# A change to a kernel

A Trainium2 kernel in Tile for eight cores. Each change is traced through the code before it is run; then its result is given, and at the end why.

## The inputs

From the reference program:

~~~python
kernel_name = 'mk_prb_d2_jaxref_r8_97765e'
~~~

The reference program's inputs, by name, type and shape, before any split over the cores:

~~~text
L0_attn_x: bfloat16 [4, 1024, 128]
L0_attn_wq: bfloat16 [128, 128]
L0_attn_aq: bfloat16 [16, 128]
L0_attn_bq: bfloat16 [128, 16]
L0_attn_wk: bfloat16 [128, 128]
L0_attn_ak: bfloat16 [16, 128]
L0_attn_bk: bfloat16 [128, 16]
L0_attn_wv: bfloat16 [128, 128]
L0_attn_av: bfloat16 [16, 128]
L0_attn_bv: bfloat16 [128, 16]
L0_attn_wo: bfloat16 [128, 128]
L0_attn_ao: bfloat16 [16, 128]
L0_attn_bo: bfloat16 [128, 16]
L0_ffn_Wr: bfloat16 [128, 8]
L0_ffn_W1: bfloat16 [8, 128, 512]
L0_ffn_W2: bfloat16 [8, 512, 128]
L0_ffn_W3: bfloat16 [8, 128, 512]
L1_attn_W: bfloat16 [768, 128]
L1_attn_b: bfloat16 [768]
L1_attn_Wd: bfloat16 [128, 256]
L1_ffn_gate_w: bfloat16 [128, 8]
L1_ffn_gate_b: bfloat16 [8]
L1_ffn_w1: bfloat16 [8, 128, 512]
L1_ffn_b1: bfloat16 [8, 512]
L1_ffn_w2: bfloat16 [8, 512, 128]
L1_ffn_b2: bfloat16 [8, 128]
~~~

## The kernel

This version passes the check below. Parts that the changes do not touch are left out, as marked.

~~~python
import concourse.bass as bass
from concourse import mybir
from concourse.masks import make_identity
AF = mybir.ActivationFunctionType
ALU = mybir.AluOpType
BF = mybir.dt.bfloat16
F32 = mybir.dt.float32
U32 = mybir.dt.uint32
AX = mybir.AxisListType
ET = mybir.EngineType
GROUPS = [
    [(0, 0, 512)],
    [(1, 0, 448), (7, 448, 64)],
    [(2, 0, 384), (6, 384, 128)],
    [(3, 0, 320), (5, 320, 192)],
    [(4, 0, 256)],
]
def input_shard_spec():
    return {"L0_attn_x": (("core_a", "core_b"), None, None)}
def kernel(tc, ins, outs):
    nc = tc.nc
    V, S, G, T = nc.vector, nc.scalar, nc.gpsimd, nc.tensor
    with tc.sbuf_pool(name="cst", bufs=1) as cst, tc.sbuf_pool(name="wk", bufs=2) as wk:
        _body(tc, nc, V, S, G, T, cst, wk, ins, outs)
def _body(tc, nc, V, S, G, T, cst, wk, ins, outs):
    ins = {k: v[tuple(slice(None) for _ in v.shape)] for k, v in ins.items()}
    def sb(name, shape, dt=F32):
        return cst.tile(list(shape), dt, name=name)
# ... lines 29 to 42 left out
    def ld_w(i):
        n = "kqvo"[i]
        ld(out=w4[:, i, :], in_=ins["L0_attn_w" + n])
        ld(out=b4[:, i, :], in_=ins["L0_attn_b" + n])
        ld(out=a4[:, i, :], in_=ins["L0_attn_a" + n])
    def ld_w13(e, n):
        ld(out=W1[:, e:e + n], in_=ins["L0_ffn_W1"][e:e + n].rearrange("e d f -> d e f"))
        ld(out=W3[:, e:e + n], in_=ins["L0_ffn_W3"][e:e + n].rearrange("e d f -> d e f"))
# ... lines 51 to 75 left out
    id_f = sb("id_f", [128, 128])
    make_identity(nc, id_f[:])
    id_b = sb("id_b", [128, 128], BF)
# ... lines 79 to 81 left out
    G.affine_select(out=msk2[:], in_=msk2[:], pattern=[[64, 2], [1, 64]], compare_op=ALU.is_ge, fill=0.0, base=0, channel_multiplier=-1)
    iota8 = sb("iota8", [128, 8])
    G.iota(iota8[:], pattern=[[1, 8]], base=0, channel_multiplier=0, allow_small_or_imprecise_dtypes=True)
    ones_f = sb("ones_f", [128, 1])
    G.memset(ones_f[:], 1.0)
    perm = sb("perm", [128, 2, 128], BF)
    kmask = sb("kmask", [128, 4])
    msk = sb("msk", [128, 1, 64], BF)
    C = sb("C", [128, 2, 17])
    def ln_rs(mv, rs):
        V.tensor_scalar(out=rs, in0=mv, scalar1=1e-5, scalar2=None, op0=ALU.add)
        S.activation(rs, rs, AF.Ln)
        S.activation(rs, rs, AF.Exp, scale=-0.5)
    def ln_apply(eng, out, x, m, r):
        eng.tensor_scalar(out=out, in0=x, scalar1=m, scalar2=r, op0=ALU.subtract, op1=ALU.mult)
    def router(lg, x32, wr, name, bias=None, eps=False, use_tanh=False):
        l = sb(name + "l", [128, 4, 8])
        if bias is None:
# ... lines 100 to 107 left out
        V.tensor_tensor(out=ex[:], in0=mx[:], in1=mx[:, :, 0:1].broadcast_to([128, 4, 8]), op=ALU.subtract)
# ... lines 109 to 129 left out
        V.tensor_tensor(out=den[:], in0=ex[:, :, 0:1], in1=ex[:, :, 1:2], op=ALU.add)
# ... lines 131 to 136 left out
        V.tensor_tensor(out=w[:], in0=ex[:, :, 0:2], in1=den[:].broadcast_to([128, 4, 2]), op=ALU.mult)
        for k, t in ((0, cb), (1, cb2)):
            V.tensor_tensor(out=t[:], in0=t[:], in1=w[:, :, k:k + 1].broadcast_to([128, 4, 8]), op=ALU.mult)
        V.tensor_tensor(out=cb[:], in0=cb[:], in1=cb2[:], op=ALU.add)
        yield cb
    cbd = nc.dram_tensor("cbd", [8, 512], F32)
    with tc.manual_schedule(engines={ET.Activation, ET.PE, ET.DVE, ET.Pool, ET.SP}):
# ... lines 144 to 146 left out
        V.reduce_sum(out=kmask[:], in_=id_f[:].rearrange("p (i j d) -> p j i d", j=4, d=8), axis=AX.XY)
# ... lines 148 to 156 left out
        with tc.psum_pool(name="ps", bufs=1) as ps:
            def bank(name, shape=(128, 512), dt=F32):
                return ps.tile(list(shape), dt, name=name, tag="hg", bufs=3)
            def bank2(name, shape=(128, 2, 512), dt=F32):
                return ps.tile(list(shape), dt, name=name, tag="sc", bufs=2)
            def bankc(name, shape=(128, 512), dt=F32):
                return ps.tile(list(shape), dt, name=name, tag="cy")
            wmt = [bankc("wm")]
            def warm(n):
                for _ in range(n):
                    T.matmul(wmt[0][:, 0:128], lhsT=id_b[:], rhs=id_b[:], start=True, stop=True)
            bT = sb("bT", [16, 4, 128], BF)
            WT = sb("WT", [128, 4, 128], BF)
            fold_t = []
            def fold_a(lo, hi, ev):
                bt = bank("bt", (16, 4, 128), BF)
                fold_t.append(bt)
                for i in range(lo, hi):
                    T.transpose(bt[:, i, :], b4[:, i, :], id_b[:])
                ev(bT[:, lo:hi], bt[:, lo:hi])
            def fold_b(lo, hi, ev):
                wt = bank("wt", (128, 4, 128))
                for i in range(lo, hi):
                    T.matmul(wt[:, i, :], lhsT=w4[:, i, :], rhs=id_b[:], start=True, stop=False)
                    T.matmul(wt[:, i, :], lhsT=a4[:, i, :], rhs=bT[:, i, :], start=False, stop=True)
                ev(WT[:, lo:hi], wt[:, lo:hi])
            def s_16th(o, i):
                S.activation(o, i, AF.Copy, scale=1.0 / 16)
            def v_16th(o, i):
                V.tensor_scalar(out=o, in0=i, scalar1=1.0 / 16, scalar2=None, op0=ALU.mult)
            st = sb("st", [128, 8, 6])
            mva = sb("mva", [128, 8, 2])
            rsa = sb("rsa", [128, 8, 1])
            nmr = sb("nmr", [128, 8, 1])
            xna = sb("xna", [128, 8, 128], BF)
            xaT = sb("xaT", [128, 2, 512], BF)
            pta = [bank2("pta%d" % h, (128, 4, 128), BF) for h in range(2)]
            warm(16)
            fold_a(0, 2, lambda o, i: None)
            for h in range(2):
                lo, hi = 4 * h, 4 * h + 4
# ... lines 198 to 211 left out
            for c in range(2, 8):
                ln_apply(V, xna[:, c, :], x_all[:, c, :], mva[:, c, 0:1], rsa[:, c, :])
            for h in range(2):
                for c in range(4):
                    T.transpose(pta[h][:, c, :], xna[:, 4 * h + c, :], id_b[:])
                V.tensor_copy(xaT[:, h, :].rearrange("d (p c) -> d c p", c=4), pta[h][:])
                warm(3)
            xo16 = sb("xo16", [128, 512], BF)
            KT = sb("KT", [128, 1024], BF)
            KTm = sb("KTm", [128, 4, 1024], BF)
            def kview(t, h):
                return t.rearrange("d (m h r) -> d m h r", h=2, r=64)[:, :, h, :]
# ... lines 224 to 230 left out
            QT = sb("QT", [128, 512], BF)
# ... lines 232 to 235 left out
            V.tensor_copy(kview(KT[:], 1), pks[1])
            V.tensor_copy(xo16[:].unsqueeze(1), xaT[:, bass.ds(h_v, 1), :])
            xoc16 = sb("xoc16", [128, 4, 128], BF)
            xoc = xoc16[:].rearrange("d c p -> d (c p)")
            warm(6)
            steps = [(j, gi, i2) for j in range(4) for gi in range(5) for i2 in range(2)]
            NS = len(steps)
            sct, Pt, cur = {}, {}, {}
            def score(s):
                j, gi, i2 = steps[s]
                sc = bank2("scr")
                for kb, off, n in GROUPS[gi]:
                    for k in range(2):
                        i = 2 * i2 + k
                        T.matmul(sc[:, k, off:off + n], lhsT=KTm[32 * i:32 * i + 32, j, 128 * kb:128 * kb + 128], rhs=QT[32 * i:32 * i + 32, 512 - n:512], start=True, stop=True)
                sct[s] = sc
            def expo(s):
                j, gi, i2 = steps[s]
                if i2 == 0:
                    Pt[(j, gi)] = wk.tile([128, 4, 512], BF, name="P", tag="P", bufs=7)
                P = Pt[(j, gi)]
                wid = GROUPS[gi][-1][1] + GROUPS[gi][-1][2]
                S.activation(P[:, 2 * i2:2 * i2 + 2, 0:wid], sct.pop(s)[:, :, 0:wid], AF.Exp, bias=-25.0, scale=1.0 / 8.0 ** 0.5)
                if i2 == 1:
                    eng = V if s == NS - 1 else G
                    for kb, off, n in GROUPS[gi]:
                        eng.tensor_tensor(out=P[:, :, off:off + 64], in0=P[:, :, off:off + 64], in1=msk[:].broadcast_to([128, 4, 64]), op=ALU.mult)
            cds = []
            def pv_group(q):
                j, gi = divmod(q, 5)
                P = Pt.pop((j, gi))
                first, last = gi == 0 and j != 1, gi == 4 and j != 0
                if first:
                    cur["ctx"] = bankc("ctx")
                ctx = cur["ctx"]
                for kb, off, n in GROUPS[gi]:
                    for i in range(4):
                        T.matmul(ctx[32 * i:32 * i + 32, 512 - n:512], lhsT=vaug[:, kb, j, i, :], rhs=P[:, i, off:off + n], start=first, stop=last, skip_group_check=True)
                if last and j < 3:
                    cd = sb("cd%d" % (j // 2), [128, 512])
                    V.tensor_copy(cd[:], ctx[:])
                    cds.append(cd)
                elif last:
                    V.tensor_tensor(out=cds[1][:], in0=cds[1][:], in1=ctx[:], op=ALU.add)
            hts, acs, xcs, cBs = {}, {}, {}, {}
            def xc_load(e):
                cBs[e] = wk.tile([128, 512], F32, name="cB", tag="cB", bufs=4)
                nc.sync.dma_start(out=cBs[e][:], in_=cbd[e:e + 1, :].partition_broadcast(128).rearrange("p o l -> p (o l)"))
            def xc(e):
                xcs[e] = sb("xc%d" % e, [128, 512], BF)
                G.tensor_tensor(out=xcs[e][:], in0=xo32[:].rearrange("d c p -> d (c p)"), in1=cBs.pop(e)[:], op=ALU.mult)
                if e + 4 < 8:
                    xc_load(e + 4)
            def ffn_ph(b):
                e, f = divmod(b, 4)
                ph = bank("ph")
                T.matmul(ph[:], lhsT=W1[:, e, f::4], rhs=xoc, start=True, stop=True)
                t = wk.tile([128, 512], F32, name="t", tag="f32", bufs=3)
                S.activation(t[:], ph[:], AF.Tanh, scale=0.5)
                u = wk.tile([128, 512], F32, name="u", tag="uu", bufs=6)
                V.scalar_tensor_tensor(out=u[:], in0=t[:], scalar=1.0, in1=ph[:], op0=ALU.add, op1=ALU.mult)
                hts[b] = u
            def ffn_pg(b):
                e, f = divmod(b, 4)
                pg = bank("pg")
                T.matmul(pg[:], lhsT=W3[:, e, f::4], rhs=xcs[e][:], start=True, stop=True)
                ac = wk.tile([128, 512], BF, name="ac", tag="ac", bufs=18)
                V.tensor_tensor(out=ac[:], in0=hts.pop(b)[:], in1=pg[:], op=ALU.mult)
                acs[b] = ac
            def ffn_y(b, y, first, last):
                e, f = divmod(b, 4)
                ac = acs.pop(b)
                for c in range(4):
                    T.matmul(y[:, c, :], lhsT=ac[:, 128 * c:128 * c + 128], rhs=W2[:, e, f, :], start=first and c == 0, stop=last and c == 3, skip_group_check=True)
# ... lines 310 to 317 left out
            Wo = sb("Wo", [128, 2, 128], BF)
            y_sb = sb("y_sb", [128, 4, 128])
            cns, st8 = [], {}
            def own():
                V.tensor_copy(x_own[:], x_all[:, bass.ds(4 * h_v, 4), :])
                V.tensor_copy(mvo[:], mva[:, bass.ds(4 * h_v, 4), 0:1])
                V.tensor_copy(rso[:], rsa[:, bass.ds(4 * h_v, 4), :])
                for c in range(4):
                    ln_apply(V, xn[:, c, :], x_own[:, c, :], mvo[:, c, :], rso[:, c, :])
                V.tensor_copy(wr[:], wr_b[:])
                V.tensor_copy(xoc16[:], xo16[:].rearrange("d (p c) -> d c p", c=4))
            def own_T():
                pt = bank("pt", (128, 4, 128))
                for c in range(4):
                    T.transpose(pt[:, c, :], xn[:, c, :], id_f[:])
                V.tensor_copy(xo32[:], pt[:])
            def values(n):
                pv = bank("pv", (128, 4, 128))
                for k in range(4):
                    kb = 4 * n + k
                    for h in range(2):
                        T.matmul(pv[64 * h:64 * h + 64, k, :], lhsT=xaT[:, h, 64 * kb:64 * kb + 64], rhs=WT[:, 2, :], start=True, stop=True)
                pvr = pv[:].rearrange("p k (i j d) -> p k i j d", j=4, d=8)
                for j in range(4):
                    o = 16 * (j % 2)
                    V.tensor_copy(vaug[:, 4 * n:4 * n + 4, j, :, o:o + 8], pvr[:, :, :, j, :])
            def ktm(j):
                V.tensor_scalar(out=KTm[:, j, :], in0=KT[:], scalar1=kmask[:, j:j + 1], scalar2=None, op0=ALU.mult)
            def logits0(lo, hi):
                if lo == 0:
                    st8["lg"] = bank("lgt", (128, 4, 8))
                for c in range(lo, hi):
                    T.matmul(st8["lg"][:, c, :], lhsT=xo32[:, c, :], rhs=wr[:, 0, :], start=True, stop=True)
                if hi == 4:
                    st8["r"] = router(st8["lg"], xo32, wr[:, 0, :], "r0")
                    next(st8["r"])
            def load_u():
                for e in range(0, 8, 4):
                    ld(out=U1[:, e:e + 4], in_=ins["L1_ffn_w1"][e:e + 4].rearrange("e d f -> d e f"))
                    ld(out=U2[:, e:e + 4], in_=ins["L1_ffn_w2"][e:e + 4].rearrange("e (p b) d -> p e b d", b=4))
            def router_act():
                next(st8["r"])
            def router_end():
                st8["cb"] = next(st8["r"])
            def combine_bcast():
                cbT_p = bank("cbT_p", (8, 4, 128))
                for c in range(4):
                    T.transpose(cbT_p[:, c, :], st8["cb"][:, c, :], id_f[:])
                cbT0 = sb("cbT0", [8, 4, 128])
                V.tensor_scalar(out=cbT0[:], in0=cbT_p[:], scalar1=0.5, scalar2=None, op0=ALU.mult)
                nc.sync.dma_start(out=cbd[:, :], in_=cbT0[:].rearrange("e c p -> e (c p)"))
                for e in range(4):
                    xc_load(e)
            def l1_wg():
                wgp = bank("wgp", (128, 6, 128), BF)
                for k in range(6):
                    T.transpose(wgp[:, k, :], wg[:, k, :], id_b[:])
                V.tensor_copy(WgT[:], wgp[:])
            def l1_wd():
                wdp = bank("wdp", (128, 2, 128), BF)
                for k in range(2):
                    T.transpose(wdp[:, k, :], wd[:, 128 * k:128 * k + 128], id_b[:])
                V.tensor_scalar(out=WdT[:], in0=wdp[:], scalar1=0.5, scalar2=None, op0=ALU.mult)
            def out_weights():
                wop = bank("wop", (128, 2, 128))
                for k in range(2):
                    T.matmul(wop[:, k, :], lhsT=perm[:, k, :], rhs=WT[:, 3, :], start=True, stop=True)
                V.tensor_copy(Wo[:], wop[:])
            def norm_a(k):
                dt_ = bank("dt_", (128, 4, 8))
                for c in range(4):
                    T.matmul(dt_[:, c, :], lhsT=cds[k][:, c::4], rhs=id_f[:, 8::16], start=True, stop=True)
                rd = wk.tile([128, 4, 8], F32, name="rd", tag="rd")
                V.reciprocal(rd[:], dt_[:])
                st8["rd%d" % k] = dt_
                rdx = wk.tile([128, 4, 8, 16], F32, name="rdx", tag="f32", bufs=3)
                V.tensor_copy(rdx[:], rd[:].unsqueeze(3).broadcast_to([128, 4, 8, 16]))
                st8["rdx%d" % k] = rdx
            good = sb("good", [128, 2, 32])
            gsum = sb("gsum", [128, 1])
            nok = sb("nok", [1, 1], mybir.dt.int32)
            def check_a(k):
                d = st8["rd%d" % k][:].rearrange("p c e -> p (c e)")
                V.tensor_scalar(out=good[:, k, :], in0=d, scalar1=1e30, scalar2=None, op0=ALU.is_le)
                V.scalar_tensor_tensor(out=good[:, k, :], in0=d, scalar=1e-25, in1=good[:, k, :], op0=ALU.is_ge, op1=ALU.mult)
            def check_b():
                V.reduce_sum(out=gsum[:], in_=good[:].rearrange("p k e -> p (k e)"), axis=AX.X)
                cnt = bankc("cnt", (1, 1))
                T.matmul(cnt[:], lhsT=gsum[:], rhs=ones_f[:], start=True, stop=True)
                V.tensor_copy(nok[:], cnt[:])
                st8["n_ok"] = nc.values_load(nok[:], min_val=0, max_val=8192)
            def norm_b(k):
                rb = bank("rb")
                for c in range(4):
                    T.matmul(rb[:, 128 * c:128 * c + 128], lhsT=st8["rdx%d" % k][:, c].rearrange("p a r -> p (a r)"), rhs=id_f[:], start=True, stop=True)
                cn = sb("cn%d" % len(cns), [128, 4, 128], BF)
                V.tensor_tensor(out=cn[:], in0=cds[k][:].rearrange("k (p c) -> k c p", c=4), in1=rb[:].rearrange("k (c p) -> k c p", c=4), op=ALU.mult)
                cns.append(cn)
            def out_proj(k, y, last):
                for c in range(4):
                    T.matmul(y[:, c, :], lhsT=cns[k][:, c, :], rhs=Wo[:, k, :], start=False, stop=last and c == 3, skip_group_check=True)
            def l1_consts():
                V.tensor_scalar(out=bgh[:], in0=bg_b[:], scalar1=0.5, scalar2=None, op0=ALU.mult)
                V.tensor_scalar(out=bgp[:], in0=bg_b[:], scalar1=0.5, scalar2=None, op0=ALU.add)
                V.tensor_copy(gbf[:], gb_b[:])
                V.tensor_copy(b1f[:], b1_b[:])
                V.memset(C[:], 1.0)
            bgh = sb("bgh", [128, 6])
            bgp = sb("bgp", [128, 6])
            gbf = sb("gbf", [128, 8])
            b1f = sb("b1f", [128, 8, 4])
            fill = {
                1: [lambda: values(0)],
                2: [own_T, lambda: values(1)],
                3: [lambda: logits0(0, 2)],
                4: [lambda: logits0(2, 4)],
                5: [lambda: ktm(1)],
                6: [router_act, router_end],
                8: [combine_bcast],
                9: [load_u, lambda: ktm(2)],
                16: [lambda: ktm(3)],
                17: [lambda: fold_a(3, 4, v_16th)],
                18: [lambda: fold_b(3, 4, V.tensor_copy)],
                19: [out_weights],
                21: [l1_wg],
                22: [l1_wd],
                23: [l1_consts],
                26: [lambda: norm_a(0)],
                27: [lambda: check_a(0)],
                29: [lambda: norm_b(0)],
            }
            def exact_attention():
                one = bass.ds
                def pt_(shape, name):
                    return wk.tile(list(shape), F32, name=name, tag="P", bufs=7)
                qt2 = sb("qt2", [128, 2, 4])
                G.iota(qt2[:], pattern=[[64, 2], [256, 4]], base=0, channel_multiplier=1, allow_small_or_imprecise_dtypes=True)
                G.tensor_scalar(out=qt2[64:128], in0=qt2[64:128], scalar1=64.0, scalar2=None, op0=ALU.add)
                qt = sb("qt", [128, 4])
                V.tensor_copy(qt[:].unsqueeze(1), qt2[:, one(h_v, 1), :])
# ... lines 458 to 461 left out
                qk = wk.tile([128, 512], F32, name="qk", tag="cB", bufs=4)
# ... lines 463 to 466 left out
                mxf = mx[:].rearrange("q c j i -> q (c j) i")
                ma = pt_([128, 1024], "ma")
                ss = pt_([128, 1024], "ss")
                Qc = wk.tile([128, 128], BF, name="Qc", tag="ac", bufs=18)
                Kc = wk.tile([128, 1024], BF, name="Kc", tag="uu", bufs=6)
                with tc.For_i(0, 16) as qj:
                    qc, j = qj // 4, qj % 4
                    V.tensor_copy(Qc[:], QT[:, one(qc * 128, 128)])
                    V.tensor_copy(Kc[:].unsqueeze(1), KTm[:, one(j, 1), :])
                    V.tensor_scalar(out=ma[:], in0=kt[:], scalar1=qt[:, one(qc, 1)], scalar2=-1e30, op0=ALU.is_gt, op1=ALU.mult)
# ... lines 477 to 487 left out
                zz = wk.tile([128, 128], BF, name="zz", tag="ac", bufs=18)
                V.memset(zz[:], 0.0)
                Z = wk.tile([128, 4, 128], BF, name="Z", tag="ac", bufs=18)
                q2 = wk.tile([128, 512], BF, name="q2", tag="ac", bufs=18)
                k2 = wk.tile([128, 1024], BF, name="k2", tag="uu", bufs=6)
                ecd = pt_([128, 2, 512], "ecd")
                V.memset(ecd[:], 0.0)
                kk = wk.tile([128, 128], BF, name="kk", tag="ac", bufs=18)
                vv = wk.tile([128, 4, 32], BF, name="vv", tag="ac", bufs=18)
                keep = sb("keep", [128, 4])
                V.tensor_scalar(out=keep[:], in0=kmask[:], scalar1=-1.0, scalar2=1.0, op0=ALU.mult, op1=ALU.add)
                P = wk.tile([128, 4, 512], BF, name="P", tag="P", bufs=7)
                se = wk.tile([128, 512], F32, name="se", tag="f32", bufs=3)
                mk = wk.tile([128, 1, 512], BF, name="mk", tag="ac", bufs=18)
                with tc.For_i(0, 4) as j:
# ... lines 503 to 513 left out
                    with tc.For_i(0, 8) as kb:
# ... lines 515 to 523 left out
                        for i in range(4):
                            T.matmul(ctx[32 * i:32 * i + 32, :], lhsT=vv[:, i, :], rhs=P[:, i, :], start=False, stop=False, skip_group_check=True)
                    V.tensor_tensor(out=ecd[:, one(j // 2, 1), :], in0=ecd[:, one(j // 2, 1), :], in1=ctx[:].unsqueeze(1), op=ALU.add)
                for k in range(2):
                    V.tensor_copy(cds[k][:], ecd[:, k, :])
                    norm_a(k)
                    norm_b(k)
                for k in range(2):
                    for c in range(4):
                        T.matmul(yl[:, c, :], lhsT=cns[2 + k][:, c, :], rhs=Wo[:, k, :], start=k == 0 and c == 0, stop=k == 1 and c == 3, skip_group_check=True)
                V.tensor_tensor(out=yl[:], in0=yl[:], in1=ysv[:], op=ALU.add)
            F0, P0 = 9, 14
            PV = {4 + 2 * q: [q] for q in range(10)}
            PV.update({28: [10], 29: [11], 30: [12], 31: [13], 32: [14], 37: [15, 16], 38: [17], 39: [18]})
            WIN = ((23, 27, 2), (33, 36, 2))
            nb, ng, ny, win = 0, 0, 0, None
            fold_a(2, 3, v_16th)
            score(0)
            fold_b(2, 3, V.tensor_copy)
            own()
            for s in range(NS):
                if s + 1 < NS:
                    score(s + 1)
                expo(s)
                for f in fill.get(s, []):
                    f()
                if s < 4:
                    warm(6)
                if 12 <= s < 20:
                    xc(s - 12)
                if s >= F0 and nb < 32:
                    ffn_ph(nb)
                    nb += 1
                for q in PV.get(s, []):
                    pv_group(q)
                for n, (lo, hi, k) in enumerate(WIN):
                    if s == lo:
                        win = bankc("yw", (128, 4, 128))
                        first_y = ny
                    if lo <= s <= hi:
                        for i in range(k):
                            if ny < ng:
                                ffn_y(ny, win, ny == first_y, False)
                                ny += 1
                    if s == hi:
                        V.tensor_tensor(out=y_sb[:], in0=y_sb[:] if n else x_own[:], in1=win[:], op=ALU.add)
                if s >= P0:
                    for _ in range(2 if s % 3 == 2 else 1):
                        if ng < nb:
                            ffn_pg(ng)
                            ng += 1
            yl = bank2("yl", (128, 4, 128))
            for c in range(4):
                T.matmul(yl[:, c, :], lhsT=id_f[:], rhs=y_sb[:, c, :], start=c == 0, stop=False, skip_group_check=True)
            def ffn_step(k):
                nonlocal nb, ng, ny
                if nb < 32:
                    ffn_ph(nb)
                    nb += 1
                for _ in range(k):
                    if ny < ng:
                        ffn_y(ny, yl, False, False)
                        ny += 1
                if ng < nb:
                    ffn_pg(ng)
                    ng += 1
            pv_group(19)
            ffn_step(3)
            norm_a(1)
            check_a(1)
            ffn_step(4)
            norm_b(1)
            check_b()
            S.preload_act_table_set("natural_log_exp_and_others")
            while ny < 32:
                ffn_step(4)
            ysv = sb("ysv", [128, 4, 128])
            S.copy(ysv[:], yl[:])
            out_proj(0, yl, False)
            out_proj(1, yl, True)
            with tc.If(st8["n_ok"] < 8192):
                exact_attention()
            x1 = sb("x1", [128, 4, 128])
            st1 = sb("st1", [128, 4, 6])
            mv1 = sb("mv1", [128, 4, 2])
            rs1 = sb("rs1", [128, 4, 1])
            xn1 = sb("xn1", [128, 4, 128])
            for c in range(4):
                V.bn_stats(out=st1[:, c, :], in_=yl[:, c, :])
            for c in range(4):
                V.bn_aggr(out=mv1[:, c, :], in_=st1[:, c, :])
            ln_rs(mv1[:, :, 1:2], rs1[:])
            nm1 = sb("nm1", [128, 4, 1])
            V.scalar_tensor_tensor(out=nm1[:, 2:4], in0=mv1[:, 2:4, 0:1], scalar=-1.0, in1=rs1[:, 2:4], op0=ALU.mult, op1=ALU.mult)
            pt1 = bank("pt1", (128, 4, 128))
            for c in (0, 2, 1, 3):
                if c < 2:
                    ln_apply(V, xn1[:, c, :], yl[:, c, :], mv1[:, c, 0:1], rs1[:, c, :])
                else:
                    S.activation(xn1[:, c, :], yl[:, c, :], AF.Identity, bias=nm1[:, c, :], scale=rs1[:, c, :])
            S.preload_act_table_set("gelu_and_others")
            wmt[0] = bankc("wm1")
            warm(24)
            for c in (0, 2, 1, 3):
                T.transpose(pt1[:, c, :], xn1[:, c, :], id_f[:])
                warm(2)
            xp16 = sb("xp16", [128, 4, 128], BF)
            xp32 = sb("xp32", [128, 4, 128])
            V.tensor_copy(xp16[:], pt1[:])
            V.tensor_copy(xp32[:], pt1[:])
            S.copy(x1[:], yl[:])
            warm(6)
            xpl = xp16[:].rearrange("d c p -> d p c")
            xpc = xp16[:].rearrange("d c p -> d (c p)")
            phs, accs, ys = {}, {}, {}
            def l1_ph(b):
                e, f = divmod(b, 4)
                ph = bank("ph")
                T.matmul(ph[:], lhsT=U1[:, e, f::4], rhs=xpc, start=True, stop=True)
                phs[b] = ph
            def l1_act(b):
                e, f = divmod(b, 4)
                ac = wk.tile([128, 512], BF, name="ac", tag="ac", bufs=18)
                S.activation(ac[:], phs.pop(b)[:], AF.Gelu, bias=b1f[:, e, f:f + 1])
                accs[b] = ac
            def l1_y(b):
                e, f = divmod(b, 4)
                if f == 0:
                    ys[e] = (bankc if e % 3 == 2 else bank2)("y", (128, 4, 128))
                y = ys[e]
                ac = accs.pop(b)
                for c in range(4):
                    T.matmul(y[:, c, :], lhsT=ac[:, 128 * c:128 * c + 128], rhs=U2[:, e, f, :], start=f == 0 and c == 0, stop=f == 3 and c == 3, skip_group_check=True)
                if f == 3 and e > 0:
                    l1_comb(e)
            def l1_comb(e):
                y = ys[e]
                for c in range(4):
                    V.scalar_tensor_tensor(out=(ob if e == 7 else x1)[:, c, :], in0=y[:, c, :], scalar=l1["cb"][:, c, e:e + 1], in1=x1[:, c, :], op0=ALU.mult, op1=ALU.add)
# ... lines 663 to 666 left out
            def gate_mm(n):
                g, k = gts[n]
                z = bank("z")
                T.matmul(z[:], lhsT=WgT[:, 2 * k + g, :], rhs=xpl, start=True, stop=True)
                zt[n] = z
            def gate_act(n):
                g, k = gts[n]
                t = wk.tile([128, 512], F32, name="t", tag="uu" if k == 1 else "f32", bufs=6 if k == 1 else 3)
                S.activation(t[:], zt[n][:], AF.Tanh, bias=bgh[:, 2 * k + g:2 * k + g + 1], scale=0.5)
                zt[n] = (zt[n], t)
                if k == 0:
                    G.tensor_scalar(out=Ft[:, g, :], in0=t[:], scalar1=0.5, scalar2=0.5, op0=ALU.mult, op1=ALU.add)
                if k == 2:
                    sg = wk.tile([128, 512], F32, name="sg", tag="uu", bufs=6)
                    G.tensor_scalar(out=sg[:], in0=t[:], scalar1=0.5, scalar2=0.5, op0=ALU.mult, op1=ALU.add)
                    V.scalar_tensor_tensor(out=sg[:], in0=zt[n][0][:], scalar=bgp[:, 4 + g:5 + g], in1=sg[:], op0=ALU.add, op1=ALU.max)
                    sgs[g] = sg
                if k == 1:
                    V.scalar_tensor_tensor(out=Ut[:, g, :], in0=t[:], scalar=1.0, in1=sgs[g][:], op0=ALU.add, op1=ALU.mult)
# ... lines 686 to 696 left out
            def logits1(lo, hi):
                if lo == 0:
                    l1["lg"] = bank2("lg1", (128, 4, 8))
                for c in range(lo, hi):
                    T.matmul(l1["lg"][:, c, :], lhsT=xp32[:, c, :], rhs=wr[:, 1, :], start=True, stop=True)
            def route_a():
                l1["r"] = router(l1["lg"], xp32, wr[:, 1, :], "r1", bias=gbf[:], eps=True, use_tanh=True)
                next(l1["r"])
            def route_b():
                next(l1["r"])
                l1["cb"] = next(l1["r"])
            def prods():
                G.tensor_copy(Fs[:], Ft[:, :, 0::64])
                pt_ = wk.tile([128, 2, 8, 32], F32, name="prd", tag="uu", bufs=6)
                G.tensor_tensor(out=pt_[:], in0=Fr[:, :, :, 0:32], in1=Fr[:, :, :, 32:64], op=ALU.mult)
                G.memset(Ft[:, :, 0::64], 0.0)
                w = 16
                while w:
                    o = pt_[:, :, :, 0:w] if w > 1 else ex[:, 1].unsqueeze(3)
                    G.tensor_tensor(out=o, in0=pt_[:, :, :, 0:w], in1=pt_[:, :, :, w:2 * w], op=ALU.mult)
                    w //= 2
            def scan(out, g):
                V.tensor_tensor_scan(out=out[:, g, :], data0=Ft[:, g, :], data1=Ut[:, g, :], initial=0.0, op0=ALU.mult, op1=ALU.add)
            def local(g):
                scan(hl, g)
                if g == 1:
                    V.tensor_copy(ex[:, 0], hl[:, :, 63::64])
# ... lines 724 to 730 left out
            def comb_T():
                cp = sb("cp", [128, 4, 16], BF)
                V.tensor_copy(cp[:, :, 0:8], l1["cb"][:])
                V.tensor_tensor(out=cp[:, :, 8:16], in0=l1["cb"][:], in1=cp[:, :, 0:8], op=ALU.subtract)
                l1["cp"] = cp
            def comb_T2():
                cp = l1["cp"]
                cbp = bankc("cbp", (16, 4, 128), BF)
                for c in range(4):
                    T.transpose(cbp[:, c, :], cp[:, c, :], id_b[:])
                V.tensor_copy(cbT[:], cbp[:])
# ... lines 742 to 797 left out
            ov = outs[0].rearrange("b (m h q c) d -> b h m q (c d)", h=2, q=16, c=4)
            for r in range(8):
                [nc.sync, nc.scalar, nc.gpsimd][(0, 2, 1, 0, 1, 2, 0, 1)[r]].dma_start(out=ov[r // 2, r % 2], in_=og[:, r, :])
~~~

## The check

Each version is built for the chip and then run in the instruction-level simulator with its race detector on. The run must end, and the outputs must be finite and agree with the reference within bounds. A version can fail by a data race, a semaphore race, a deadlock, NaN or inf, wrong values, a read of memory that it has not written, or a refusal by the build. The simulator fills memory that was never written with NaN and refuses most reads of bytes that still belong to an earlier tile. Tile gives a tile its slot at its first write; tiles of one tag take their slots in the order in which the code first writes them, while other ready work may be reordered; a deadlock over slots is found when the kernel is built.

## Change 1, to the kernel above

~~~diff
--- before.py
+++ after.py
@@ -157,8 +157,10 @@
         with tc.psum_pool(name="ps", bufs=1) as ps:
             def bank(name, shape=(128, 512), dt=F32):
                 return ps.tile(list(shape), dt, name=name, tag="hg", bufs=3)
-            def bank2(name, shape=(128, 2, 512), dt=F32):
-                return ps.tile(list(shape), dt, name=name, tag="sc", bufs=2)
+            p4 = tc.psum_pool(name="p4", bufs=1)
+            p4t = p4.__enter__()
+            def bank2(name, shape=(128, 512), dt=F32):
+                return p1t.tile(list(shape), dt, name=name, tag="y", bufs=4)
             def bankc(name, shape=(128, 512), dt=F32):
                 return ps.tile(list(shape), dt, name=name, tag="cy")
             wmt = [bankc("wm")]
@@ -190,7 +192,6 @@
             nmr = sb("nmr", [128, 8, 1])
             xna = sb("xna", [128, 8, 128], BF)
             xaT = sb("xaT", [128, 2, 512], BF)
-            pta = [bank2("pta%d" % h, (128, 4, 128), BF) for h in range(2)]
             warm(16)
             fold_a(0, 2, lambda o, i: None)
             for h in range(2):
@@ -212,9 +213,10 @@
             for c in range(2, 8):
                 ln_apply(V, xna[:, c, :], x_all[:, c, :], mva[:, c, 0:1], rsa[:, c, :])
             for h in range(2):
-                for c in range(4):
-                    T.transpose(pta[h][:, c, :], xna[:, 4 * h + c, :], id_b[:])
-                V.tensor_copy(xaT[:, h, :].rearrange("d (p c) -> d c p", c=4), pta[h][:])
+                pta = bank("pta", (128, 4, 128), BF)
+                for c in range(4):
+                    T.transpose(pta[:, c, :], xna[:, 4 * h + c, :], id_b[:])
+                V.tensor_copy(xaT[:, h, :].rearrange("d (p c) -> d c p", c=4), pta[:])
                 warm(3)
             xo16 = sb("xo16", [128, 512], BF)
             KT = sb("KT", [128, 1024], BF)
@@ -238,28 +240,24 @@
             xoc16 = sb("xoc16", [128, 4, 128], BF)
             xoc = xoc16[:].rearrange("d c p -> d (c p)")
             warm(6)
-            steps = [(j, gi, i2) for j in range(4) for gi in range(5) for i2 in range(2)]
+            steps = [(j, gi) for j in range(4) for gi in range(5)]
             NS = len(steps)
             sct, Pt, cur = {}, {}, {}
             def score(s):
-                j, gi, i2 = steps[s]
-                sc = bank2("scr")
+                j, gi = steps[s]
+                sc = p4t.tile([128, 4, 512], F32, name="scr", tag="sc")
                 for kb, off, n in GROUPS[gi]:
-                    for k in range(2):
-                        i = 2 * i2 + k
-                        T.matmul(sc[:, k, off:off + n], lhsT=KTm[32 * i:32 * i + 32, j, 128 * kb:128 * kb + 128], rhs=QT[32 * i:32 * i + 32, 512 - n:512], start=True, stop=True)
+                    for i in range(4):
+                        T.matmul(sc[:, i, off:off + n], lhsT=KTm[32 * i:32 * i + 32, j, 128 * kb:128 * kb + 128], rhs=QT[32 * i:32 * i + 32, 512 - n:512], start=True, stop=True)
                 sct[s] = sc
             def expo(s):
-                j, gi, i2 = steps[s]
-                if i2 == 0:
-                    Pt[(j, gi)] = wk.tile([128, 4, 512], BF, name="P", tag="P", bufs=7)
-                P = Pt[(j, gi)]
+                j, gi = steps[s]
+                P = Pt[(j, gi)] = wk.tile([128, 4, 512], BF, name="P", tag="P", bufs=6)
                 wid = GROUPS[gi][-1][1] + GROUPS[gi][-1][2]
-                S.activation(P[:, 2 * i2:2 * i2 + 2, 0:wid], sct.pop(s)[:, :, 0:wid], AF.Exp, bias=-25.0, scale=1.0 / 8.0 ** 0.5)
-                if i2 == 1:
-                    eng = V if s == NS - 1 else G
-                    for kb, off, n in GROUPS[gi]:
-                        eng.tensor_tensor(out=P[:, :, off:off + 64], in0=P[:, :, off:off + 64], in1=msk[:].broadcast_to([128, 4, 64]), op=ALU.mult)
+                S.activation(P[:, :, 0:wid], sct.pop(s)[:, :, 0:wid], AF.Exp, bias=-25.0, scale=1.0 / 8.0 ** 0.5)
+                eng = V if s == NS - 1 else G
+                for kb, off, n in GROUPS[gi]:
+                    eng.tensor_tensor(out=P[:, :, off:off + 64], in0=P[:, :, off:off + 64], in1=msk[:].broadcast_to([128, 4, 64]), op=ALU.mult)
             cds = []
             def pv_group(q):
                 j, gi = divmod(q, 5)
@@ -290,9 +288,14 @@
                 e, f = divmod(b, 4)
                 ph = bank("ph")
                 T.matmul(ph[:], lhsT=W1[:, e, f::4], rhs=xoc, start=True, stop=True)
+                hts[b] = ph
+            def ffn_t(b):
                 t = wk.tile([128, 512], F32, name="t", tag="f32", bufs=3)
-                S.activation(t[:], ph[:], AF.Tanh, scale=0.5)
-                u = wk.tile([128, 512], F32, name="u", tag="uu", bufs=6)
+                S.activation(t[:], hts[b][:], AF.Tanh, scale=0.5)
+                hts[b] = (t, hts[b])
+            def ffn_u(b):
+                t, ph = hts[b]
+                u = wk.tile([128, 512], F32, name="u", tag="uu", bufs=8)
                 V.scalar_tensor_tensor(out=u[:], in0=t[:], scalar=1.0, in1=ph[:], op0=ALU.add, op1=ALU.mult)
                 hts[b] = u
             def ffn_pg(b):
@@ -415,7 +418,7 @@
                 cns.append(cn)
             def out_proj(k, y, last):
                 for c in range(4):
-                    T.matmul(y[:, c, :], lhsT=cns[k][:, c, :], rhs=Wo[:, k, :], start=False, stop=last and c == 3, skip_group_check=True)
+                    T.matmul(y[:, c, :], lhsT=cns[k][:, c, :], rhs=Wo[:, k, :], start=k == 0 and c == 0, stop=last and c == 3, skip_group_check=True)
             def l1_consts():
                 V.tensor_scalar(out=bgh[:], in0=bg_b[:], scalar1=0.5, scalar2=None, op0=ALU.mult)
                 V.tensor_scalar(out=bgp[:], in0=bg_b[:], scalar1=0.5, scalar2=None, op0=ALU.add)
@@ -427,29 +430,23 @@
             gbf = sb("gbf", [128, 8])
             b1f = sb("b1f", [128, 8, 4])
             fill = {
-                1: [lambda: values(0)],
-                2: [own_T, lambda: values(1)],
-                3: [lambda: logits0(0, 2)],
-                4: [lambda: logits0(2, 4)],
-                5: [lambda: ktm(1)],
-                6: [router_act, router_end],
-                8: [combine_bcast],
-                9: [load_u, lambda: ktm(2)],
-                16: [lambda: ktm(3)],
-                17: [lambda: fold_a(3, 4, v_16th)],
-                18: [lambda: fold_b(3, 4, V.tensor_copy)],
-                19: [out_weights],
-                21: [l1_wg],
-                22: [l1_wd],
-                23: [l1_consts],
-                26: [lambda: norm_a(0)],
-                27: [lambda: check_a(0)],
-                29: [lambda: norm_b(0)],
+                0: [lambda: values(0), own_T],
+                1: [lambda: values(1), lambda: logits0(0, 4)],
+                2: [lambda: ktm(1), router_act, router_end],
+                3: [combine_bcast, load_u],
+                5: [lambda: ktm(2)],
+                7: [lambda: fold_a(3, 4, v_16th)],
+                8: [lambda: fold_b(3, 4, V.tensor_copy)],
+                9: [out_weights, lambda: ktm(3)],
+                10: [l1_wg],
+                11: [l1_wd],
+                12: [l1_consts, lambda: norm_a(0), lambda: check_a(0)],
+                13: [lambda: norm_b(0)],
             }
             def exact_attention():
                 one = bass.ds
                 def pt_(shape, name):
-                    return wk.tile(list(shape), F32, name=name, tag="P", bufs=7)
+                    return wk.tile(list(shape), F32, name=name, tag="P", bufs=6)
                 qt2 = sb("qt2", [128, 2, 4])
                 G.iota(qt2[:], pattern=[[64, 2], [256, 4]], base=0, channel_multiplier=1, allow_small_or_imprecise_dtypes=True)
                 G.tensor_scalar(out=qt2[64:128], in0=qt2[64:128], scalar1=64.0, scalar2=None, op0=ALU.add)
@@ -468,7 +465,7 @@
                 ma = pt_([128, 1024], "ma")
                 ss = pt_([128, 1024], "ss")
                 Qc = wk.tile([128, 128], BF, name="Qc", tag="ac", bufs=18)
-                Kc = wk.tile([128, 1024], BF, name="Kc", tag="uu", bufs=6)
+                Kc = wk.tile([128, 1024], BF, name="Kc", tag="uu", bufs=8)
                 with tc.For_i(0, 16) as qj:
                     qc, j = qj // 4, qj % 4
                     V.tensor_copy(Qc[:], QT[:, one(qc * 128, 128)])
@@ -489,14 +486,14 @@
                 V.memset(zz[:], 0.0)
                 Z = wk.tile([128, 4, 128], BF, name="Z", tag="ac", bufs=18)
                 q2 = wk.tile([128, 512], BF, name="q2", tag="ac", bufs=18)
-                k2 = wk.tile([128, 1024], BF, name="k2", tag="uu", bufs=6)
+                k2 = wk.tile([128, 1024], BF, name="k2", tag="uu", bufs=8)
                 ecd = pt_([128, 2, 512], "ecd")
                 V.memset(ecd[:], 0.0)
                 kk = wk.tile([128, 128], BF, name="kk", tag="ac", bufs=18)
                 vv = wk.tile([128, 4, 32], BF, name="vv", tag="ac", bufs=18)
                 keep = sb("keep", [128, 4])
                 V.tensor_scalar(out=keep[:], in0=kmask[:], scalar1=-1.0, scalar2=1.0, op0=ALU.mult, op1=ALU.add)
-                P = wk.tile([128, 4, 512], BF, name="P", tag="P", bufs=7)
+                P = wk.tile([128, 4, 512], BF, name="P", tag="P", bufs=6)
                 se = wk.tile([128, 512], F32, name="se", tag="f32", bufs=3)
                 mk = wk.tile([128, 1, 512], BF, name="mk", tag="ac", bufs=18)
                 with tc.For_i(0, 4) as j:
@@ -530,32 +527,39 @@
                     norm_b(k)
                 for k in range(2):
                     for c in range(4):
-                        T.matmul(yl[:, c, :], lhsT=cns[2 + k][:, c, :], rhs=Wo[:, k, :], start=k == 0 and c == 0, stop=k == 1 and c == 3, skip_group_check=True)
-                V.tensor_tensor(out=yl[:], in0=yl[:], in1=ysv[:], op=ALU.add)
-            F0, P0 = 9, 14
-            PV = {4 + 2 * q: [q] for q in range(10)}
-            PV.update({28: [10], 29: [11], 30: [12], 31: [13], 32: [14], 37: [15, 16], 38: [17], 39: [18]})
-            WIN = ((23, 27, 2), (33, 36, 2))
+                        T.matmul(yo[:, c, :], lhsT=cns[2 + k][:, c, :], rhs=Wo[:, k, :], start=k == 0 and c == 0, stop=k == 1 and c == 3, skip_group_check=True)
+            TN = {s: 2 for s in range(3, 19)}
+            PG = {s: 3 if s % 2 else 2 for s in range(6, 20)}
+            PV = {2: [0, 1], 13: [10, 11], 14: [12, 13], 15: [14], 18: [15, 16, 17], 19: [18]}
+            PV.update({q + 1: [q] for q in range(2, 10)})
+            WIN = ((11, 12, 6), (16, 17, 6))
+            XC = {s: s - 5 for s in range(5, 13)}
             nb, ng, ny, win = 0, 0, 0, None
+            def pg(n):
+                nonlocal ng
+                for _ in range(n):
+                    if ng < nu:
+                        ffn_pg(ng)
+                        ng += 1
             fold_a(2, 3, v_16th)
             score(0)
             fold_b(2, 3, V.tensor_copy)
             own()
+            nu = 0
             for s in range(NS):
-                if s + 1 < NS:
-                    score(s + 1)
                 expo(s)
+                tn, gn = TN.get(s, 0), PG.get(s, 0)
+                pg(1 if gn else 0)
+                if tn:
+                    ffn_ph(nb)
+                for q in PV.get(s, []):
+                    pv_group(q)
+                if tn > 1:
+                    ffn_ph(nb + 1)
+                if s in XC:
+                    xc(XC[s])
                 for f in fill.get(s, []):
                     f()
-                if s < 4:
-                    warm(6)
-                if 12 <= s < 20:
-                    xc(s - 12)
-                if s >= F0 and nb < 32:
-                    ffn_ph(nb)
-                    nb += 1
-                for q in PV.get(s, []):
-                    pv_group(q)
                 for n, (lo, hi, k) in enumerate(WIN):
                     if s == lo:
                         win = bankc("yw", (128, 4, 128))
@@ -567,49 +571,55 @@
                                 ny += 1
                     if s == hi:
                         V.tensor_tensor(out=y_sb[:], in0=y_sb[:] if n else x_own[:], in1=win[:], op=ALU.add)
-                if s >= P0:
-                    for _ in range(2 if s % 3 == 2 else 1):
-                        if ng < nb:
-                            ffn_pg(ng)
-                            ng += 1
+                pg(gn - 1)
+                if s < 2:
+                    warm(8)
+                for i in range(tn):
+                    ffn_t(nb + i)
+                if s + 1 < NS:
+                    score(s + 1)
+                for i in range(tn):
+                    ffn_u(nb + i)
+                nb += tn
+                nu = nb
+            p4.__exit__(None, None, None)
+            p1 = tc.psum_pool(name="p1", bufs=1)
+            p1t = p1.__enter__()
             yl = bank2("yl", (128, 4, 128))
-            for c in range(4):
-                T.matmul(yl[:, c, :], lhsT=id_f[:], rhs=y_sb[:, c, :], start=c == 0, stop=False, skip_group_check=True)
-            def ffn_step(k):
-                nonlocal nb, ng, ny
-                if nb < 32:
-                    ffn_ph(nb)
-                    nb += 1
+            yo = bank2("yo", (128, 4, 128))
+            first_y = ny
+            def ys_(k):
+                nonlocal ny
                 for _ in range(k):
                     if ny < ng:
-                        ffn_y(ny, yl, False, False)
+                        ffn_y(ny, yl, ny == first_y, False)
                         ny += 1
-                if ng < nb:
-                    ffn_pg(ng)
-                    ng += 1
             pv_group(19)
-            ffn_step(3)
+            ys_(4)
             norm_a(1)
             check_a(1)
-            ffn_step(4)
+            pg(4)
+            ys_(4)
             norm_b(1)
+            pg(4)
+            out_proj(0, yo, False)
+            out_proj(1, yo, True)
             check_b()
             S.preload_act_table_set("natural_log_exp_and_others")
-            while ny < 32:
-                ffn_step(4)
+            pg(32)
+            ys_(32)
             ysv = sb("ysv", [128, 4, 128])
-            S.copy(ysv[:], yl[:])
-            out_proj(0, yl, False)
-            out_proj(1, yl, True)
+            V.tensor_tensor(out=ysv[:], in0=yl[:], in1=y_sb[:], op=ALU.add)
             with tc.If(st8["n_ok"] < 8192):
                 exact_attention()
             x1 = sb("x1", [128, 4, 128])
+            V.tensor_tensor(out=x1[:], in0=yo[:], in1=ysv[:], op=ALU.add)
             st1 = sb("st1", [128, 4, 6])
             mv1 = sb("mv1", [128, 4, 2])
             rs1 = sb("rs1", [128, 4, 1])
             xn1 = sb("xn1", [128, 4, 128])
             for c in range(4):
-                V.bn_stats(out=st1[:, c, :], in_=yl[:, c, :])
+                V.bn_stats(out=st1[:, c, :], in_=x1[:, c, :])
             for c in range(4):
                 V.bn_aggr(out=mv1[:, c, :], in_=st1[:, c, :])
             ln_rs(mv1[:, :, 1:2], rs1[:])
@@ -618,9 +628,9 @@
             pt1 = bank("pt1", (128, 4, 128))
             for c in (0, 2, 1, 3):
                 if c < 2:
-                    ln_apply(V, xn1[:, c, :], yl[:, c, :], mv1[:, c, 0:1], rs1[:, c, :])
+                    ln_apply(V, xn1[:, c, :], x1[:, c, :], mv1[:, c, 0:1], rs1[:, c, :])
                 else:
-                    S.activation(xn1[:, c, :], yl[:, c, :], AF.Identity, bias=nm1[:, c, :], scale=rs1[:, c, :])
+                    S.activation(xn1[:, c, :], x1[:, c, :], AF.Identity, bias=nm1[:, c, :], scale=rs1[:, c, :])
             S.preload_act_table_set("gelu_and_others")
             wmt[0] = bankc("wm1")
             warm(24)
@@ -631,7 +641,6 @@
             xp32 = sb("xp32", [128, 4, 128])
             V.tensor_copy(xp16[:], pt1[:])
             V.tensor_copy(xp32[:], pt1[:])
-            S.copy(x1[:], yl[:])
             warm(6)
             xpl = xp16[:].rearrange("d c p -> d p c")
             xpc = xp16[:].rearrange("d c p -> d (c p)")
@@ -649,7 +658,7 @@
             def l1_y(b):
                 e, f = divmod(b, 4)
                 if f == 0:
-                    ys[e] = (bankc if e % 3 == 2 else bank2)("y", (128, 4, 128))
+                    ys[e] = bank2("y", (128, 4, 128))
                 y = ys[e]
                 ac = accs.pop(b)
                 for c in range(4):
@@ -671,13 +680,13 @@
                 zt[n] = z
             def gate_act(n):
                 g, k = gts[n]
-                t = wk.tile([128, 512], F32, name="t", tag="uu" if k == 1 else "f32", bufs=6 if k == 1 else 3)
+                t = wk.tile([128, 512], F32, name="t", tag="uu" if k == 1 else "f32", bufs=8 if k == 1 else 3)
                 S.activation(t[:], zt[n][:], AF.Tanh, bias=bgh[:, 2 * k + g:2 * k + g + 1], scale=0.5)
                 zt[n] = (zt[n], t)
                 if k == 0:
                     G.tensor_scalar(out=Ft[:, g, :], in0=t[:], scalar1=0.5, scalar2=0.5, op0=ALU.mult, op1=ALU.add)
                 if k == 2:
-                    sg = wk.tile([128, 512], F32, name="sg", tag="uu", bufs=6)
+                    sg = wk.tile([128, 512], F32, name="sg", tag="uu", bufs=8)
                     G.tensor_scalar(out=sg[:], in0=t[:], scalar1=0.5, scalar2=0.5, op0=ALU.mult, op1=ALU.add)
                     V.scalar_tensor_tensor(out=sg[:], in0=zt[n][0][:], scalar=bgp[:, 4 + g:5 + g], in1=sg[:], op0=ALU.add, op1=ALU.max)
                     sgs[g] = sg
@@ -707,7 +716,7 @@
                 l1["cb"] = next(l1["r"])
             def prods():
                 G.tensor_copy(Fs[:], Ft[:, :, 0::64])
-                pt_ = wk.tile([128, 2, 8, 32], F32, name="prd", tag="uu", bufs=6)
+                pt_ = wk.tile([128, 2, 8, 32], F32, name="prd", tag="uu", bufs=8)
                 G.tensor_tensor(out=pt_[:], in0=Fr[:, :, :, 0:32], in1=Fr[:, :, :, 32:64], op=ALU.mult)
                 G.memset(Ft[:, :, 0::64], 0.0)
                 w = 16
@@ -798,3 +807,4 @@
             ov = outs[0].rearrange("b (m h q c) d -> b h m q (c d)", h=2, q=16, c=4)
             for r in range(8):
                 [nc.sync, nc.scalar, nc.gpsimd][(0, 2, 1, 0, 1, 2, 0, 1)[r]].dma_start(out=ov[r // 2, r % 2], in_=og[:, r, :])
+            p1.__exit__(None, None, None)
~~~

### Trace

1. Hunks, in order.
 - PSUM: tag "sc" (2 slots of 2 banks) leaves pool `ps`. New pool `p4` holds one four-bank `scr`. `bank2` becomes a one-bank tile of pool `p1`, tag "y", 4 slots.
 - `pta` moves to tag "hg".
 - Steps become 20 (j, gi), with one Exp over four banks. "P" goes from 7 to 6 slots.
 - `ffn_ph` splits into `ffn_ph`, `ffn_t`, `ffn_u`. "uu" goes from 6 to 8.
 - `out_proj` starts its own group in `yo`.
 - `fill`, `PV`, `WIN`, `TN`, `PG`, `XC` are re-timed.
 - The tail has `yl` and `yo` in `p1`, `ysv = yl + y_sb`, `x1 = yo + ysv`. Layer norm reads `x1`; `S.copy(x1...)` goes.
 - L1's `y` tiles are all in tag "y". `p1` exits at the end.

2. PSUM space. `ps` holds hg 3 and cy 1, 4 banks. `scr` is 4·512·4 = 8192 B, 4 banks: 8 of 8. `p4.__exit__` precedes `p1.__enter__`, and "y" takes 4 one-bank slots: 8 again. SBUF: "uu" adds 2·2048 B and "P" drops 4096 B, so these two cancel.

3. Does `bank2` run before `p1t` exists? Printed calls are `yl`, `yo`, `y`, `lg1`, all after `p1.__enter__()`. `pta` and `scr` no longer use it. The creation of `pks` is left out, so nothing is claimed for it; it is an open place.

4. `score`: `sc[:, i, off:off + n]` from row strip 32i goes to bank i, so row tiles never share a bank, as the PSUM page of the Trainium skill requires of different row tiles. Columns: group 1 writes 0..447 and 448..511, and `wid` = 512; group 4 writes 0..255, and `wid` = 256. Exp reads only written columns. Its 2048 elements lie within the 4K PSUM limit the ScalarE page gives. The single slot: `expo(s)` precedes `score(s + 1)` in the code, and the ACT read frees it, so there is no cycle.

5. The cy slot. `warm(8)` runs at s = 0, 1. ctx q0..1 at s=2, q2..9 at s=3..10, copied to `cd0` at s=10. Window s=11,12 uses `yw` and ends in the V add. ctx q10..14 runs at s=13,14,15, copied. Window 16,17. ctx q15..17 at s=18, q18 at s=19, q19 after the loop. Then `cnt`, `wm1`. No two lifetimes interleave, and every q comes at or after its `expo(q)`.

6. "P" with 6 slots: at s=13, P 10..13 are live (4); at s=18, 15..18 (4). At s=2, three. It fits in the main loop. In `exact_attention`, the printed tiles are `ma`, `ss`, `ecd`, `P`; the others of that tag are left out, so its total cannot be formed.

7. Can hg deadlock, since two `ph` live across `fill` and `pg`? At s=7: `pg(1)` takes a slot, `ph` and `ph` take the others; `fold_a`'s `bt` waits for the ac multiply on V, issued with that pg. `bt` is freed by `ev`, then the two later pg take that slot in turn, each freed by its own V multiply. That multiply needs only `u` of an earlier step (`ng < nu`). Then `ffn_t` and `ffn_u` free the two `ph`. Tile allocates from free slots, so the third slot turns over alone. At s=12 `dt_` holds it until `check_a(0)` in the same step. At s=13 `rb` is freed by `cn`. At s=3 `cbT_p` is freed by the V scale. No fill at s ≥ 3 needs two hg slots at once. The last `lgt` reader comes by s=2 in program order, as `router_end` runs there.

8. Tag "f32", 3 slots: at s=12 `rdx` is taken, then two `t`: exactly 3. The two `t` end in `ffn_u` at s=12; `rdx` is read by `norm_b(0)` in s=13's fill, before the next `ffn_t`. It closes.

9. FFN counts. nb = 2(s−2) after step s: 32 after s=18. ng: s=6 gives 2, s=7 gives 5, s=8 7, s=9 10, s=11 15, s=12 17, s=15 24 (cap), s=18 30, s=19 32. "uu" peak is 8−2 = 6 at s=6, against 8. "ac": 13 before the first window's y; ny reaches 12 at s=12 and 24 at s=17; 8 are left. All are under 18. For `xcs[e]`: `xc(0)` at s=5, `xc(1)` at s=6, `xc(7)` at s=12; b=0 at s=6, b=4 at s=7, b=28 at s=18 or later. In time. The "cB" load of e+4 follows the `pop` and multiply of e, so 4 slots suffice.

10. `hts` types: `ph`, then `(t, ph)`, then `u`. `pg` touches b < nu only, and `nu = nb` follows `ffn_u`. No stale kind is read.

11. Weights. `ktm(1)` at s=2, `score(5)` at the end of s=4. `ktm(2)` at s=5, `score(10)` at s=9. `ktm(3)` at s=9, `score(15)` at s=14. `values(0)`, `values(1)` at s=0, 1, before pv at s=2. `own_T` at s=0, logits at s=1. `fold_a(3,4)` s=7, `fold_b` s=8, `Wo` s=9. `norm_a(0)` at s=12 follows `cd0`. All written first.

12. Accumulation. `first_y` = 24: the first matmul into `yl` has start with c=0, clearing the whole bank's bits; c=1..3 find clear bits and overwrite. By the PSUM page, one start per bank is the right idiom. The same holds in `yo` with k==0, c==0. `yl` never gets stop, but all its matmuls carry `skip_group_check=True`, and that page says that on hardware last_mm has no observable effect and a synchronised mid-group read is allowed. `y_sb` holds x_own plus 24 blocks, `yl` the last 8, `yo` the projection: x1 is the old sum. Each V add has one PSUM input, legal.

13. The fallback writes `yo` with a fresh start. `ysv` is computed before the If, and x1 after it, so no second add is needed. Its left-out PSUM tiles are not judged.

14. L1: slots of "y" were two plus one, now four. `yl` frees at `ysv`, `yo` at `x1`. `lg1` and the held y(0) share four slots, more room than before. `l1_comb` updates x1 after layer norm has read it, through tile dependencies. Any use of `bank2` by the GRU would be in lines left out.

15. `pta` on hg: each of two tiles is 1 KiB per partition, freed by its V copy; at most `bt` and a `wt` sit beside them. The 2-byte transposes write aligned even runs.

16. Nothing printed fails. The riskiest access is the hg slot under two live `ph`, closed by `if ng < nu` and by each pg's own V multiply. The remaining doubt lies in possible left-out callers of `bank2` and in the "P" count of the fallback. The forecast is a pass.

Verdict before the run: it passes the check (chance of passing: 77 in 100).

### Result

The version passed the check.

## Why change 1 passed

A near version deadlocked:

~~~text
concourse.bass_interp.DeadlockException: Deadlock detected!
Tile ctx_459 (needed by I-460, InstMatmult from kernel.py::273) is waiting for a slot of tag 'cy' of pool 'ps' (bufs=1); all of that tag's slots are held by wm_194.
If the tiles on a line above must be live at the same time, raise bufs= for their tag or give some of them another tag.
Core 0, ins I-461, InstMatmult from kernel.py::273 deadlocked waiting for instruction I-460, InstMatmult from kernel.py::273 to start in instruction I-461
Core 0, ins I-462, InstMatmult from kernel.py::273 deadlocked waiting for instruction I-461, InstMatmult from kernel.py::273 to start in instruction I-462
[cut]
~~~

From that version to this one (the hunks that bear on the fault; 6 others are left out):

~~~diff
--- before.py
+++ after.py
@@ -566,5 +573,5 @@
                         V.tensor_tensor(out=y_sb[:], in0=y_sb[:] if n else x_own[:], in1=win[:], op=ALU.add)
                 pg(gn - 1)
-                if s < 3:
+                if s < 2:
                     warm(8)
                 for i in range(tn):
~~~

The change most easily breaks at the one slot of tag "cy". `wmt = [bankc("wm")]` holds it from the first matmul into `wm` to the last, and `bankc("ctx")` in `pv_group(0)` needs the same slot. `PV` now starts at `2: [0, 1]`, and within a step `pv_group` comes before `warm(8)`. With `if s < 2:` the last matmul into `wm` falls at s=1, before ctx's first write at s=2, so `wm` can be released first.

The near version has `if s < 3:`. At s=2 its ctx matmul needs the slot, while eight more matmuls into `wm` follow on the same tensor queue. `tc.manual_schedule` lists `ET.PE`, so PE's matmuls keep the order in which the code writes them, and ctx waits for a release that lies behind it. The message names exactly this: `ctx_459`, needed by I-460, waits for tag 'cy' (bufs=1), held by `wm_194`; I-461 and I-462 queue behind.

In the kernel before the change `if s < 4: warm(6)` was safe because `PV` started at s=4. The rule comes from the message and the code: with one slot, on an engine whose order `tc.manual_schedule` fixes, the old tile's last use on that engine must precede the next tile's first write in queue order.

On a chip. No chip run of this version is shown, and a pass in the simulator leaves that open.

The trace in hindsight. The forecast was right. Step 5 decided it: it puts `warm(8)` at s = 0, 1 and the first ctx at s=2, and closes the slot's order through the windows, `cnt` and `wm1`. Step 16 ranks the hg slot as riskiest; the near run broke on cy, which step 5 had already closed. Steps 3, 6, 13 and 14 left possible callers of `bank2`, the fallback's "P" tiles, its PSUM tiles and the GRU open because those lines are left out. The pass settles that the build accepts them; whether the fallback's arm executed is not shown.

To carry over. When a change moves the first use of a one-slot PSUM tag earlier on an engine whose order `tc.manual_schedule` fixes, check that every use on that engine of the tile holding that slot, filler matmuls such as `warm` included, comes before the new tile's first write on the same in-order queue.
